# A change to a kernel

A Trainium2 kernel in Tile for eight cores. Each change is traced through the code before it is run; then its result is given, and at the end why.

## The inputs

From the reference program:

~~~python
kernel_name = 'mk_xattn_ffn_d1_seqx_r8_110481'
~~~

The reference program's inputs, by name, type and shape, before any split over the cores:

~~~text
x: bfloat16 [2, 512, 128]
ctx_1024: bfloat16 [2, 77, 128]
L0_xattn_W_q: bfloat16 [128, 1024]
L0_xattn_W_kv: bfloat16 [128, 2048]
L0_xattn_W_out: bfloat16 [1024, 128]
L0_xattn_ln_gamma: bfloat16 [128]
L0_xattn_ln_beta: bfloat16 [128]
L0_ffn_Wg: bfloat16 [128, 8]
L0_ffn_bg: bfloat16 [8]
L0_ffn_W1: bfloat16 [8, 128, 512]
L0_ffn_b1: bfloat16 [8, 512]
L0_ffn_W3: bfloat16 [8, 128, 512]
L0_ffn_b3: bfloat16 [8, 512]
L0_ffn_W2: bfloat16 [8, 512, 128]
L0_ffn_b2: bfloat16 [8, 128]
~~~

## The kernel

This version passes the check below.

~~~python
import concourse.bass as bass
from concourse import mybir
BF = mybir.dt.bfloat16
FH = mybir.dt.float16
F32 = mybir.dt.float32
ALU = mybir.AluOpType
ACT = mybir.ActivationFunctionType
AX = mybir.AxisListType
ET = mybir.EngineType
EPS = 1e-5
E = 8
def input_shard_spec():
    return {
        "x": ("core_a", ("core_b", "hbm"), None),
        "ctx_1024": ("core_a", None, None),
    }
def kernel(tc, ins, outs):
    nc = tc.nc
    out = outs[0]
    v, s, t, g = nc.vector, nc.scalar, nc.tensor, nc.gpsimd
    with tc.sbuf_pool(name="sb", bufs=1) as P, tc.sbuf_pool(name="wk", bufs=4) as K, \
            tc.psum_pool(name="ps", bufs=1) as PS, \
            tc.manual_schedule(engines={ET.PE, ET.Activation, ET.DVE, ET.Pool, ET.SP}):
        B = PS.tile([128, 8, 512], F32, name="banks")
        ones = P.tile([128, 128], BF, name="ones")
        v.memset(ones[:], 1.0)
        def dummy(n):
            for _ in range(n):
                t.matmul(B[:, 7, 0:128], ones[:], ones[:], start=True, stop=True)
        x = P.tile([128, 128], BF, name="x")
        ctx = P.tile([77, 128], BF, name="ctx")
        gb = P.tile([2, 128], BF, name="gb")
        wq = P.tile([128, 1024], BF, name="wq")
        wk = P.tile([128, 1024], BF, name="wk")
        wv = P.tile([128, 1024], BF, name="wv")
        wo = P.tile([128, 8, 128], BF, name="wo")
        wg = P.tile([128, E], BF, name="wg")
        bg = P.tile([1, E], BF, name="bg")
        b1 = P.tile([E, 512], BF, name="b1")
        b3 = P.tile([E, 512], BF, name="b3")
        b2 = P.tile([E, 128], BF, name="b2")
        nc.sync.dma_start(out=x[:], in_=ins["x"][0])
        nc.scalar.dma_start(out=gb[0:1, :], in_=ins["L0_xattn_ln_gamma"][None, :])
        nc.scalar.dma_start(out=ctx[:], in_=ins["ctx_1024"][0])
        nc.scalar.dma_start(out=gb[1:2, :], in_=ins["L0_xattn_ln_beta"][None, :])
        nc.sync.dma_start(out=wk[:], in_=ins["L0_xattn_W_kv"][:, 0:1024])
        nc.sync.dma_start(out=wq[:], in_=ins["L0_xattn_W_q"][:, :])
        nc.sync.dma_start(out=wv[:], in_=ins["L0_xattn_W_kv"][:, 1024:2048])
        nc.sync.dma_start(out=b1[:], in_=ins["L0_ffn_b1"][:, :])
        nc.sync.dma_start(out=b3[:], in_=ins["L0_ffn_b3"][:, :])
        nc.sync.dma_start(out=wo[:], in_=ins["L0_xattn_W_out"].rearrange("(c p) d -> p c d", p=128))
        w1, w3, w2 = [], [], []
        for q in range(4):
            a1 = P.tile([128, 2, 512], BF, name=f"w1_{q}")
            a3 = P.tile([128, 2, 512], BF, name=f"w3_{q}")
            a2 = P.tile([128, 2, 4, 128], BF, name=f"w2_{q}")
            sl = slice(2 * q, 2 * q + 2)
            nc.sync.dma_start(out=a1[:], in_=ins["L0_ffn_W1"][sl].rearrange("e p f -> p e f"))
            nc.sync.dma_start(out=a3[:], in_=ins["L0_ffn_W3"][sl].rearrange("e p f -> p e f"))
            if q == 0:
                nc.sync.dma_start(out=wg[:], in_=ins["L0_ffn_Wg"][:, :])
                nc.sync.dma_start(out=bg[:], in_=ins["L0_ffn_bg"][None, :])
                nc.sync.dma_start(out=b2[:], in_=ins["L0_ffn_b2"][:, :])
            nc.sync.dma_start(out=a2[:], in_=ins["L0_ffn_W2"][sl].rearrange("e (p c) d -> p e c d", c=4))
            for i in range(2):
                w1.append(a1[:, i, :])
                w3.append(a3[:, i, :])
                w2.append(a2[:, i, :, :])
        s.preload_act_table_set("natural_log_exp_and_others")
        ident = P.tile([128, 128], BF, name="ident")
        idf = P.tile([128, 128], F32, name="idf")
        onef = P.tile([128, 128], F32, name="onef")
        idh = P.tile([128, 128], FH, name="idh")
        eps1 = P.tile([128, 1], F32, name="eps1")
        eps2 = P.tile([128, 1], F32, name="eps2")
        g.affine_select(out=ident[:], in_=ones[:], pattern=[[-1, 128]], compare_op=ALU.is_equal,
                        fill=0.0, base=0, channel_multiplier=1)
        g.memset(eps1[:], EPS * EPS)
        g.memset(eps2[:], EPS)
        g.tensor_copy(out=idh[:], in_=ident[:])
        g.memset(onef[:], 1.0)
        g.affine_select(out=idf[:], in_=onef[:], pattern=[[-1, 128]], compare_op=ALU.is_equal,
                        fill=0.0, base=0, channel_multiplier=1)
        V = P.tile([77, 16, 65], FH, name="V")
        g.memset(V[:, :, 64:65], 1.0)
        def lnstats(src, eps, mul):
            st = K.tile([128, 6], F32, name="st")
            mv = K.tile([128, 2], F32, name="mv")
            ll = K.tile([128, 1], F32, name="ll")
            rs = K.tile([128, 1], F32, name="rs")
            v.bn_stats(out=st[:], in_=src)
            v.bn_aggr(out=mv[:], in_=st[:])
            s.activation(out=ll[:], in_=mv[:, 1:2], func=ACT.Ln, scale=mul, bias=eps[:])
            s.activation(out=rs[:], in_=ll[:], func=ACT.Exp, scale=-0.5)
            return mv, rs
        def lnapply(src, dst, mv, rs):
            v.tensor_scalar(out=dst, in0=src, scalar1=mv[:, 0:1], scalar2=rs[:], op0=ALU.subtract, op1=ALU.mult)
        dummy(18)
        xn = P.tile([128, 128], FH, name="xn")
        mv, rs = lnstats(x[:], eps1, 1.0 + EPS)
        t.matmul(B[:, 7, 128:205], ctx[:], ident[0:77, 0:77], start=True, stop=True)
        ctxT = P.tile([128, 77], BF, name="ctxT")
        v.tensor_copy(out=ctxT[:], in_=B[:, 7, 128:205])
        dummy(4)
        lnapply(x[:], xn[:], mv, rs)
        gbT = P.tile([128, 2], F32, name="gbT")
        t.matmul(B[:, 7, 208:210], gb[:], ident[0:2, 0:2], start=True, stop=True)
        s.copy(out=gbT[:], in_=B[:, 7, 208:210])
        t.matmul(B[:, 7, 256:384], xn[:], idh[:], start=True, stop=True)
        xnT = P.tile([128, 128], FH, name="xnT")
        v.tensor_scalar(out=xnT[:], in0=B[:, 7, 256:384], scalar1=gbT[:, 0:1], scalar2=gbT[:, 1:2], op0=ALU.mult, op1=ALU.add)
        kT = P.tile([128, 8, 77], FH, name="kT")
        qT = P.tile([128, 8, 128], FH, name="qT")
        def bk(i, n=4, w=128):
            return B[:, i, 0:n * w].rearrange("p (c j) -> p c j", c=n)
        for h in range(2):
            for c in range(4):
                cc = 4 * h + c
                t.matmul(bk(h, 4, 77)[:, c, :], wk[:, cc * 128:(cc + 1) * 128], ctxT[:], start=True, stop=True)
        s.copy(out=kT[:, 0:4, :], in_=bk(0, 4, 77))
        s.copy(out=kT[:, 4:8, :], in_=bk(1, 4, 77))
        dummy(2)
        for h in range(2):
            for c in range(4):
                cc = 4 * h + c
                t.matmul(bk(2 + h)[:, c, :], wq[:, cc * 128:(cc + 1) * 128], xnT[:], start=True, stop=True)
        v.tensor_scalar(out=qT[:, 0:4, :], in0=bk(2), scalar1=0.125, scalar2=None, op0=ALU.mult)
        s.mul(out=qT[:, 4:8, :], in_=bk(3), mul=0.125)
        sb = (0, 2)
        stb = (4, 0)
        nm = P.tile([128, 4, 2, 2], BF, name="nm")
        pT = P.tile([77, 4, 2, 2, 128], FH, name="pT")
        def scores(h):
            for c in range(4):
                for par in range(2):
                    rows = slice(64 * par, 64 * par + 64)
                    t.matmul(bk(sb[h] + par, 4, 77)[:, c, :], qT[rows, 4 * h + c, :], kT[rows, 4 * h + c, :],
                             start=True, stop=True)
        def scoresT(h):
            for c in range(4):
                for par in range(2):
                    rows = slice(64 * par, 64 * par + 64)
                    t.matmul(bk(stb[h] + par)[0:77, c, :], kT[rows, 4 * h + c, :], qT[rows, 4 * h + c, :],
                             start=(c == 0), stop=False, skip_group_check=True)
        def rowmax(i):
            h, cp = divmod(i, 2)
            v.tensor_reduce(out=nm[:, i, :, :],
                            in_=B[:, sb[h]:sb[h] + 2, 154 * cp:154 * cp + 154].rearrange("p a (c j) -> p a c j", c=2),
                            axis=AX.X, op=ALU.max, negate=True)
        def expo(i):
            h, cp = divmod(i, 2)
            for ci in range(2):
                for par in range(2):
                    t.matmul(bk(stb[h] + par)[0:77, 2 * cp + ci, :], nm[:, i, par, ci:ci + 1].to_broadcast([128, 77]),
                             ident[:], start=False, stop=True, skip_group_check=True)
            s.activation(out=pT[:, i, :, :, :],
                         in_=B[0:77, stb[h]:stb[h] + 2, 256 * cp:256 * cp + 256].rearrange("p a (c j) -> p a c j", c=2),
                         func=ACT.Exp)
        oh = P.tile([128, 8, 128], FH, name="oh")
        ol = P.tile([128, 8, 128], FH, name="ol")
        us = {}
        pob = (2, 3, 4, 5)
        pub = (6, 6, 2, 3)
        puo = (0, 256, 0, 0)
        py = B[:, 0, 0:128]
        def attnv(i):
            po = bk(pob[i], 4, 65)
            for ci in range(2):
                for par in range(2):
                    t.matmul(po[:, 2 * ci + par, :], pT[:, i, par, ci, :], V[:, 2 * (2 * i + ci) + par, :],
                             start=True, stop=True)
        def norm(i):
            po = bk(pob[i], 4, 65)
            ri = K.tile([128, 4, 1], F32, name="ri")
            us[i] = K.tile([128, 4, 64], F32, name="u")
            v.reciprocal(out=ri[:], in_=po[:, :, 64:65])
            v.tensor_tensor(out=us[i][:], in0=po[:, :, 0:64], in1=ri[:].to_broadcast([128, 4, 64]), op=ALU.mult)
        def pu(i):
            return B[:, pub[i], puo[i]:puo[i] + 256].rearrange("p (c j) -> p c j", c=2)
        def utrans(i):
            for ci in range(2):
                t.transpose(pu(i)[:, ci, :], us[i][:, 2 * ci:2 * ci + 2, :].rearrange("p a d -> p (a d)"), idf[:])
        def ohi(i):
            s.copy(out=oh[:, 2 * i:2 * i + 2, :], in_=pu(i))
        def olo(i):
            v.tensor_tensor(out=ol[:, 2 * i:2 * i + 2, :], in0=pu(i), in1=oh[:, 2 * i:2 * i + 2, :], op=ALU.subtract)
        def outproj(i, src):
            for ci in range(2):
                c = 2 * i + ci
                t.matmul(py, src[:, c, :], wo[:, c, :], start=(c == 0 and src is oh), stop=(c == 7 and src is ol),
                         skip_group_check=True)
        def vproj(h):
            t.matmul(B[0:77, 6, :], ctxT[:], wv[:, 512 * h:512 * h + 512], start=True, stop=True)
            s.copy(out=V[:, 8 * h:8 * h + 8, 0:64], in_=B[0:77, 6, :].rearrange("p (a d) -> p a d", d=64))
        bs = P.tile([128, 2, 64], BF, name="bs")
        bb = P.tile([128, 128], BF, name="bb")
        def biasrows1():
            for k, b in enumerate((b1, b3)):
                for c in range(4):
                    o = 128 + 32 * k + 8 * c
                    t.matmul(B[:, 7, o:o + 8], b[:, c::4], ident[0:E, 0:E], start=True, stop=True)
            v.tensor_copy(out=bs[:], in_=B[:, 7:8, 128:192].to_broadcast([128, 2, 64]))
        def biasrows2():
            t.matmul(B[:, 7, 256:384], bs[:].rearrange("p a b -> p (a b)"), ident[:], start=True, stop=True)
            v.tensor_copy(out=bb[:], in_=B[:, 7, 256:384])
        scores(0)
        scores(1)
        rowmax(0)
        rowmax(1)
        scoresT(0)
        vproj(0)
        vproj(1)
        rowmax(2)
        rowmax(3)
        expo(0)
        expo(1)
        biasrows1()
        scoresT(1)
        biasrows2()
        expo(2)
        attnv(0)
        norm(0)
        expo(3)
        attnv(1)
        utrans(0)
        norm(1)
        ohi(0)
        olo(0)
        attnv(2)
        utrans(1)
        norm(2)
        ohi(1)
        outproj(0, oh)
        olo(1)
        attnv(3)
        outproj(0, ol)
        utrans(2)
        norm(3)
        ohi(2)
        outproj(1, oh)
        utrans(3)
        outproj(1, ol)
        olo(2)
        ohi(3)
        outproj(2, oh)
        outproj(2, ol)
        olo(3)
        outproj(3, oh)
        dummy(3)
        outproj(3, ol)
        x2 = P.tile([128, 128], F32, name="x2")
        v.tensor_tensor(out=x2[:], in0=py, in1=x[:], op=ALU.add)
        def hb(e, k):
            return bk(2 * (e % 3) + k)
        def bias(e, r=0):
            for k in range(2):
                j = 32 * (2 * r + k)
                rows = slice(j, j + 32)
                sel = ident[rows, j:j + 32].rearrange("p (c e) -> p c e", e=E)[:, :, e:e + 1]
                t.matmul(hb(e, k), bb[rows, :], sel.to_broadcast([32, 4, 128]), start=True, stop=True)
        xm = P.tile([128, 128], F32, name="xm")
        mv, rs = lnstats(x2[:], eps2, 1.0)
        bias(0, 0)
        bias(1, 1)
        bias(2, 0)
        dummy(4)
        lnapply(x2[:], xm[:], mv, rs)
        t.transpose(B[:, 7, 256:384], xm[:], idf[:])
        xT = P.tile([128, 128], FH, name="xT")
        xL = P.tile([128, 128], FH, name="xL")
        v.tensor_copy(out=xT[:], in_=B[:, 7, 256:384])
        v.tensor_tensor(out=xL[:], in0=B[:, 7, 256:384], in1=xT[:], op=ALU.subtract)
        hTs = {}
        sls = {}
        cw = P.tile([128, E], F32, name="cw")
        acc = P.tile([128, 128], F32, name="acc")
        mine = P.tile([128, 128], BF, name="mine")
        def layer1(e):
            for k, w in enumerate((w1[e], w3[e])):
                for c in range(4):
                    t.matmul(hb(e, k)[:, c, :], w[:, c::4], xT[:], start=False, stop=True, skip_group_check=True)
            sls[e] = K.tile([128, 4, 128], BF, name="sl")
            s.activation(out=sls[e][:], in_=hb(e, 0), func=ACT.Silu)
        def mult(e):
            hTs[e] = K.tile([128, 4, 128], BF, name="hT")
            v.tensor_tensor(out=hTs[e][:], in0=hb(e, 1), in1=sls[e][:], op=ALU.mult)
        def y(e):
            return B[:, 6, 128 * (e % 4):128 * (e % 4) + 128]
        def layer2(e):
            for c in range(4):
                t.matmul(y(e), hTs[e][:, c, :], w2[e][:, c, :], start=(c == 0), stop=(c == 3))
        def combine(e):
            dst = mine if e == E - 1 else acc
            v.scalar_tensor_tensor(out=dst[:], in0=y(e), scalar=cw[:, e:e + 1], in1=acc[:], op0=ALU.mult, op1=ALU.add)
        m8 = P.tile([128, E], F32, name="m8")
        mh = P.tile([128, 1], F32, name="mh")
        th = P.tile([128, E], F32, name="th")
        nu = P.tile([128, E], F32, name="nu")
        de = P.tile([128, E], F32, name="de")
        ex = P.tile([128, E], F32, name="ex")
        ms = P.tile([128, E], F32, name="ms")
        sm = P.tile([128, 1], F32, name="sm")
        sa = P.tile([128, 1], F32, name="sa")
        rc = P.tile([128, 1], F32, name="rc")
        pl = B[:, 7, 128:136]
        layer1(0)
        t.matmul(pl, xT[:], wg[:], start=True, stop=False)
        t.matmul(pl, xL[:], wg[:], start=False, stop=False)
        t.matmul(pl, ones[0:1, :], bg[:], start=False, stop=True)
        v.max(out=m8[:], in_=pl)
        v.tensor_scalar(out=mh[:], in0=m8[:, 0:1], scalar1=-0.5, scalar2=None, op0=ALU.mult)
        mult(0)
        layer1(1)
        s.activation(out=th[:], in_=pl, func=ACT.Tanh, scale=0.5, bias=mh[:])
        g.tensor_scalar(out=nu[:], in0=th[:], scalar1=1.0, scalar2=None, op0=ALU.add)
        v.tensor_scalar(out=de[:], in0=th[:], scalar1=-1.0, scalar2=1.0, op0=ALU.mult, op1=ALU.add)
        v.reciprocal(out=de[:], in_=de[:])
        mult(1)
        layer1(2)
        v.tensor_tensor(out=ex[:], in0=nu[:], in1=de[:], op=ALU.mult)
        v.tensor_reduce(out=sa[:], in_=ex[:], axis=AX.X, op=ALU.add)
        v.scalar_tensor_tensor(out=ms[:], in0=pl, scalar=m8[:, 1:2], in1=ex[:], op0=ALU.is_ge, op1=ALU.mult, accum_out=sm[:])
        layer2(0)
        bias(3)
        layer1(3)
        mult(2)
        v.scalar_tensor_tensor(out=sm[:], in0=sa[:], scalar=1e-6, in1=sm[:], op0=ALU.mult, op1=ALU.add)
        v.reciprocal(out=rc[:], in_=sm[:])
        v.tensor_scalar(out=cw[:], in0=ms[:], scalar1=rc[:], scalar2=None, op0=ALU.mult)
        layer2(1)
        bias(4)
        layer1(4)
        mult(3)
        cT = P.tile([E, 128], BF, name="cT")
        t.transpose(B[0:E, 7, 256:384], cw[:], idf[:])
        s.copy(out=cT[:], in_=B[0:E, 7, 256:384])
        layer2(2)
        bias(5)
        layer1(5)
        t.matmul(B[:, 7, 384:512], cT[:], b2[:], start=True, stop=True)
        mult(4)
        v.tensor_tensor(out=acc[:], in0=B[:, 7, 384:512], in1=x2[:], op=ALU.add)
        combine(0)
        layer2(3)
        bias(6)
        layer1(6)
        combine(1)
        mult(5)
        combine(2)
        layer2(4)
        bias(7)
        layer1(7)
        combine(3)
        mult(6)
        layer2(5)
        combine(4)
        mult(7)
        layer2(6)
        combine(5)
        dummy(4)
        layer2(7)
        combine(6)
        combine(7)
        every = P.tile([64, 8, 2, 128], BF, name="every")
        with tc.collective(replica_groups=[list(range(8))], shared_outs=[every[:]], sems=1) as cc:
            (recv,) = cc.sems
            cc.remote_dma_broadcast_einops(every[:], mine[:], remote_sem=recv, repeat="R (p t) f -> S p R t f",
                                           sizes={"p": 64, "t": 2})
            cc.wait_inc(recv, 16, acquire=[every[:]])
        nc.sync.dma_start(out=out.rearrange("b s d -> (b s) d").rearrange("(r p t) f -> p r t f", r=8, t=2), in_=every[:])
~~~

## The check

Each version is built for the chip and then run in the instruction-level simulator with its race detector on. The run must end, and the outputs must be finite and agree with the reference within bounds. A version can fail by a data race, a semaphore race, a deadlock, NaN or inf, wrong values, a read of memory that it has not written, or a refusal by the build. The simulator fills memory that was never written with NaN and refuses most reads of bytes that still belong to an earlier tile. Tile gives a tile its slot at its first write; tiles of one tag take their slots in the order in which the code first writes them, while other ready work may be reordered; a deadlock over slots is found when the kernel is built.

## Change 1, to the kernel above

~~~diff
--- before.py
+++ after.py
@@ -24,9 +24,9 @@
         B = PS.tile([128, 8, 512], F32, name="banks")
         ones = P.tile([128, 128], BF, name="ones")
         v.memset(ones[:], 1.0)
-        def dummy(n):
+        def dummy(n, bank=7):
             for _ in range(n):
-                t.matmul(B[:, 7, 0:128], ones[:], ones[:], start=True, stop=True)
+                t.matmul(B[:, bank, 0:128], ones[:], ones[:], start=True, stop=True)
         x = P.tile([128, 128], BF, name="x")
         ctx = P.tile([77, 128], BF, name="ctx")
         gb = P.tile([2, 128], BF, name="gb")
@@ -41,7 +41,7 @@
         b2 = P.tile([E, 128], BF, name="b2")
         nc.sync.dma_start(out=x[:], in_=ins["x"][0])
         nc.scalar.dma_start(out=gb[0:1, :], in_=ins["L0_xattn_ln_gamma"][None, :])
-        nc.scalar.dma_start(out=ctx[:], in_=ins["ctx_1024"][0])
+        nc.sync.dma_start(out=ctx[:], in_=ins["ctx_1024"][0])
         nc.scalar.dma_start(out=gb[1:2, :], in_=ins["L0_xattn_ln_beta"][None, :])
         nc.sync.dma_start(out=wk[:], in_=ins["L0_xattn_W_kv"][:, 0:1024])
         nc.sync.dma_start(out=wq[:], in_=ins["L0_xattn_W_q"][:, :])
@@ -116,58 +116,56 @@
         for h in range(2):
             for c in range(4):
                 cc = 4 * h + c
-                t.matmul(bk(h, 4, 77)[:, c, :], wk[:, cc * 128:(cc + 1) * 128], ctxT[:], start=True, stop=True)
-        s.copy(out=kT[:, 0:4, :], in_=bk(0, 4, 77))
-        s.copy(out=kT[:, 4:8, :], in_=bk(1, 4, 77))
+                t.matmul(bk(4 + h, 4, 77)[:, c, :], wk[:, cc * 128:(cc + 1) * 128], ctxT[:], start=True, stop=True)
+        s.copy(out=kT[:, 0:4, :], in_=bk(4, 4, 77))
+        s.copy(out=kT[:, 4:8, :], in_=bk(5, 4, 77))
         dummy(2)
         for h in range(2):
             for c in range(4):
                 cc = 4 * h + c
-                t.matmul(bk(2 + h)[:, c, :], wq[:, cc * 128:(cc + 1) * 128], xnT[:], start=True, stop=True)
-        v.tensor_scalar(out=qT[:, 0:4, :], in0=bk(2), scalar1=0.125, scalar2=None, op0=ALU.mult)
-        s.mul(out=qT[:, 4:8, :], in_=bk(3), mul=0.125)
-        sb = (0, 2)
-        stb = (4, 0)
-        nm = P.tile([128, 4, 2, 2], BF, name="nm")
-        pT = P.tile([77, 4, 2, 2, 128], FH, name="pT")
+                t.matmul(bk(h)[:, c, :], wq[:, cc * 128:(cc + 1) * 128], xnT[:], start=True, stop=True)
+        v.tensor_scalar(out=qT[:, 0:4, :], in0=bk(0), scalar1=0.125, scalar2=None, op0=ALU.mult)
+        s.mul(out=qT[:, 4:8, :], in_=bk(1), mul=0.125)
+        sb = (2, 3, 0, 1)
+        stb = (4, 5, 6, 3)
+        nm = P.tile([128, 4, 4], BF, name="nm")
+        pT = P.tile([77, 4, 4, 128], FH, name="pT")
+        def paired(h, fn):
+            seen = set()
+            for flip in range(2):
+                for ci in range(2):
+                    for par in range(2):
+                        i = 2 * h + (par ^ flip)
+                        fn(i, ci, par, slice(64 * par, 64 * par + 64), i not in seen)
+                        seen.add(i)
         def scores(h):
+            def one(i, ci, par, rows, first):
+                t.matmul(bk(sb[i], 4, 77)[:, 2 * ci + par, :], qT[rows, 2 * i + ci, :], kT[rows, 2 * i + ci, :],
+                         start=True, stop=True)
+            paired(h, one)
+        def scoresT(h):
+            def one(i, ci, par, rows, first):
+                t.matmul(bk(stb[i])[0:77, 2 * ci + par, :], kT[rows, 2 * i + ci, :], qT[rows, 2 * i + ci, :],
+                         start=first, stop=False, skip_group_check=True)
+            paired(h, one)
+        def rowmax(i):
+            v.tensor_reduce(out=nm[:, i, :], in_=bk(sb[i], 4, 77), axis=AX.X, op=ALU.max, negate=True)
+        def expo(i):
             for c in range(4):
-                for par in range(2):
-                    rows = slice(64 * par, 64 * par + 64)
-                    t.matmul(bk(sb[h] + par, 4, 77)[:, c, :], qT[rows, 4 * h + c, :], kT[rows, 4 * h + c, :],
-                             start=True, stop=True)
-        def scoresT(h):
-            for c in range(4):
-                for par in range(2):
-                    rows = slice(64 * par, 64 * par + 64)
-                    t.matmul(bk(stb[h] + par)[0:77, c, :], kT[rows, 4 * h + c, :], qT[rows, 4 * h + c, :],
-                             start=(c == 0), stop=False, skip_group_check=True)
-        def rowmax(i):
-            h, cp = divmod(i, 2)
-            v.tensor_reduce(out=nm[:, i, :, :],
-                            in_=B[:, sb[h]:sb[h] + 2, 154 * cp:154 * cp + 154].rearrange("p a (c j) -> p a c j", c=2),
-                            axis=AX.X, op=ALU.max, negate=True)
-        def expo(i):
-            h, cp = divmod(i, 2)
-            for ci in range(2):
-                for par in range(2):
-                    t.matmul(bk(stb[h] + par)[0:77, 2 * cp + ci, :], nm[:, i, par, ci:ci + 1].to_broadcast([128, 77]),
-                             ident[:], start=False, stop=True, skip_group_check=True)
-            s.activation(out=pT[:, i, :, :, :],
-                         in_=B[0:77, stb[h]:stb[h] + 2, 256 * cp:256 * cp + 256].rearrange("p a (c j) -> p a c j", c=2),
-                         func=ACT.Exp)
+                t.matmul(bk(stb[i])[0:77, c, :], nm[:, i, c:c + 1].to_broadcast([128, 77]), ident[:],
+                         start=False, stop=True, skip_group_check=True)
+            s.activation(out=pT[:, i, :, :], in_=bk(stb[i])[0:77], func=ACT.Exp)
         oh = P.tile([128, 8, 128], FH, name="oh")
         ol = P.tile([128, 8, 128], FH, name="ol")
         us = {}
-        pob = (2, 3, 4, 5)
-        pub = (6, 6, 2, 3)
-        puo = (0, 256, 0, 0)
-        py = B[:, 0, 0:128]
+        pob = (0, 1, 4, 5)
+        pub = (2, 6, 0, 1)
+        py = B[:, 7, 0:128]
         def attnv(i):
             po = bk(pob[i], 4, 65)
             for ci in range(2):
                 for par in range(2):
-                    t.matmul(po[:, 2 * ci + par, :], pT[:, i, par, ci, :], V[:, 2 * (2 * i + ci) + par, :],
+                    t.matmul(po[:, 2 * ci + par, :], pT[:, i, 2 * ci + par, :], V[:, 2 * (2 * i + ci) + par, :],
                              start=True, stop=True)
         def norm(i):
             po = bk(pob[i], 4, 65)
@@ -176,7 +174,7 @@
             v.reciprocal(out=ri[:], in_=po[:, :, 64:65])
             v.tensor_tensor(out=us[i][:], in0=po[:, :, 0:64], in1=ri[:].to_broadcast([128, 4, 64]), op=ALU.mult)
         def pu(i):
-            return B[:, pub[i], puo[i]:puo[i] + 256].rearrange("p (c j) -> p c j", c=2)
+            return B[:, pub[i], 0:256].rearrange("p (c j) -> p c j", c=2)
         def utrans(i):
             for ci in range(2):
                 t.transpose(pu(i)[:, ci, :], us[i][:, 2 * ci:2 * ci + 2, :].rearrange("p a d -> p (a d)"), idf[:])
@@ -190,8 +188,9 @@
                 t.matmul(py, src[:, c, :], wo[:, c, :], start=(c == 0 and src is oh), stop=(c == 7 and src is ol),
                          skip_group_check=True)
         def vproj(h):
-            t.matmul(B[0:77, 6, :], ctxT[:], wv[:, 512 * h:512 * h + 512], start=True, stop=True)
-            s.copy(out=V[:, 8 * h:8 * h + 8, 0:64], in_=B[0:77, 6, :].rearrange("p (a d) -> p a d", d=64))
+            b = (7, 2)[h]
+            t.matmul(B[0:77, b, :], ctxT[:], wv[:, 512 * h:512 * h + 512], start=True, stop=True)
+            s.copy(out=V[:, 8 * h:8 * h + 8, 0:64], in_=B[0:77, b, :].rearrange("p (a d) -> p a d", d=64))
         bs = P.tile([128, 2, 64], BF, name="bs")
         bb = P.tile([128, 128], BF, name="bb")
         def biasrows1():
@@ -209,17 +208,17 @@
         rowmax(1)
         scoresT(0)
         vproj(0)
-        vproj(1)
         rowmax(2)
         rowmax(3)
         expo(0)
         expo(1)
+        vproj(1)
+        scoresT(1)
+        expo(2)
         biasrows1()
-        scoresT(1)
-        biasrows2()
-        expo(2)
         attnv(0)
         norm(0)
+        biasrows2()
         expo(3)
         attnv(1)
         utrans(0)
@@ -246,12 +245,12 @@
         outproj(2, ol)
         olo(3)
         outproj(3, oh)
-        dummy(3)
+        dummy(3, 3)
         outproj(3, ol)
         x2 = P.tile([128, 128], F32, name="x2")
         v.tensor_tensor(out=x2[:], in0=py, in1=x[:], op=ALU.add)
         def hb(e, k):
-            return bk(2 * (e % 3) + k)
+            return bk((2 + 2 * (e % 3) + k) % 6)
         def bias(e, r=0):
             for k in range(2):
                 j = 32 * (2 * r + k)
@@ -263,13 +262,13 @@
         bias(0, 0)
         bias(1, 1)
         bias(2, 0)
-        dummy(4)
+        dummy(4, 6)
         lnapply(x2[:], xm[:], mv, rs)
-        t.transpose(B[:, 7, 256:384], xm[:], idf[:])
+        t.transpose(B[:, 6, 0:128], xm[:], idf[:])
         xT = P.tile([128, 128], FH, name="xT")
         xL = P.tile([128, 128], FH, name="xL")
-        v.tensor_copy(out=xT[:], in_=B[:, 7, 256:384])
-        v.tensor_tensor(out=xL[:], in0=B[:, 7, 256:384], in1=xT[:], op=ALU.subtract)
+        v.tensor_copy(out=xT[:], in_=B[:, 6, 0:128])
+        v.tensor_tensor(out=xL[:], in0=B[:, 6, 0:128], in1=xT[:], op=ALU.subtract)
         hTs = {}
         sls = {}
         cw = P.tile([128, E], F32, name="cw")
@@ -285,7 +284,7 @@
             hTs[e] = K.tile([128, 4, 128], BF, name="hT")
             v.tensor_tensor(out=hTs[e][:], in0=hb(e, 1), in1=sls[e][:], op=ALU.mult)
         def y(e):
-            return B[:, 6, 128 * (e % 4):128 * (e % 4) + 128]
+            return B[:, 6 + e % 2, 0:128]
         def layer2(e):
             for c in range(4):
                 t.matmul(y(e), hTs[e][:, c, :], w2[e][:, c, :], start=(c == 0), stop=(c == 3))
@@ -341,10 +340,10 @@
         mult(4)
         v.tensor_tensor(out=acc[:], in0=B[:, 7, 384:512], in1=x2[:], op=ALU.add)
         combine(0)
+        combine(1)
         layer2(3)
         bias(6)
         layer1(6)
-        combine(1)
         mult(5)
         combine(2)
         layer2(4)
~~~

### Trace

1. The hunks, in order.
 - `dummy(n, bank=7)`: the filler matmul may now target another bank, columns 0:128.
 - `ctx` load: moved from the scalar queue to the sync queue.
 - kT projections move from banks 0,1 to 4,5. qT projections move from 2,3 to 0,1.
 - `sb`, `stb`, `nm`, `pT`, `paired`, `scores`, `scoresT`, `rowmax`, `expo`: one bank per group i, four heads per bank.
 - `pob`, `pub`, `py`: new banks; `puo` is gone and `py` is in bank 7.
 - `attnv` and `pu`: indices follow the new shapes.
 - `vproj`: banks 7 and 2 instead of 6.
 - Call order of vproj(1), scoresT(1), expo(2), biasrows1/2 altered.
 - `dummy(3, 3)`; `hb` starts at bank 2; `dummy(4, 6)`; the xm transpose goes to bank 6.
 - `y(e)`: from four column slots of bank 6 to `B[:, 6 + e % 2, 0:128]`.
 - `combine(1)` moved before `layer2(3)`.

2. Does the `ctx` queue matter? The matmul reading `ctx[:]` still depends on that tile, and the dependency is on the DMA that wrote it. Only arrival time changes.

3. Do the new group indices agree? For i=2, ci=1, par=0: `qT[rows, 5, :]` with rows 0:64 is head 10. It goes to column 2 of the bank, `nm[:, 2, 2]`, `pT[:, 2, 2, :]`, and `V[:, 2 * (2 * 2 + 1) + 0, :]`, which is head 10. For i=0, ci=0, par=1: head 1, column 1, V index 1. Last, i=3, ci=1, par=1: chunk 7, head 15, column 3, V index 15. Exp input `bk(stb[i])[0:77]` is [77, 4, 128], equal to `pT[:, i, :, :]`. The indices agree.

4. Accumulation bits in `scoresT`. For h=0 the trips are: (i0, par0, start), (i1, par1, start), (i0, ci1, par0), (i1, ci1, par1), then flip: (i1, ci0, par0), (i0, ci0, par1), (i1, ci1, par0), (i0, ci1, par1). Each bank gets exactly one `start=first`, on its first trip. Later trips write columns whose bits are clear, so they overwrite; `expo` then adds `-max` with `start=False`. The logic holds if matmuls land in issue order.

5. Does one bank now get two row tiles? Before, `par` chose the bank, so rows 0:64 and rows 64:128 never shared one. Now at the flip boundary (i1, rows 64:128) is followed by (i1, rows 0:64), both into bank 3 in `scores(0)` and bank 5 in `scoresT(0)`. The Trainium skill's PSUM page says different row tiles may not access one bank at the same time, and that software must order them. Nothing but queue order stands between the two. In-order start and completion does not rule out an overlap of a few nanoseconds. The alternation keeps the pairs meant to run together on different banks, so the exposure is chiefly at the boundary and depends on timing. A possible bank conflict stays open.

6. Reuse of banks in attention. Banks 0,1: qT evacuation, then `scores(1)`, `rowmax(2)`/`rowmax(3)`, `attnv(0)`/`attnv(1)`, `norm`, then `utrans(2)`/`utrans(3)`: each reader precedes the next writer in the text. Bank 2: `rowmax(0)`, then vproj(1) and its copy, then `utrans(0)`. Bank 3: `rowmax(1)`, `scoresT(1)`, `expo(3)`, then `dummy(3, 3)`. Banks 4,5: kT copies, `scoresT(0)`, `expo(0)`/`expo(1)`, `attnv(2)`/`attnv(3)`. Bank 6: `scoresT(1)` for i=2, `expo(2)`, `utrans(1)`, `olo(1)`, `dummy(4, 6)`. These orders preserve the values.

7. Can something clear the bits of `py` in bank 7 midway? `outproj(0, oh)` starts it with c=0. Until `outproj(3, ol)` the other TensorE targets are banks 0, 1, 5 and 6, plus bank 3 by the filler. vproj(0), biasrows1 and biasrows2 all precede it in the text. The filler's `bank` argument is what protects the sum here.

8. V completeness: `attnv(0)` and `attnv(1)` use heads 0–7 from vproj(0); heads 8–15 come from vproj(1), which is issued before `attnv(2)`. Column 64 is the Pool memset. Closed.

9. FFN banks: `hb` gives e=0: 2,3; e=1: 4,5; e=2: 0,1; e=3: 2,3. The `bias` calls put row tiles 0 and 32 (or 64 and 96) into separate banks. `bias(2, 0)` writes banks 0,1 after `olo(2)` and `olo(3)`. The xm transpose in bank 6 is read by xT and xL before `layer2(0)`. These close.

10. Bank 7 in the FFN: `pl` at 128:136 is complete before `layer2(1)` writes 0:128. A start clears bits and not data, so `pl` survives. The cw transpose at 256:384 and the b2 product at 384:512 likewise leave y(1)'s data in 0:128.

11. Is each `y(e)` read before it is overwritten? y(0) and y(2) are both `B[:, 6, 0:128]`; y(1) and y(3) are both bank 7, 0:128. The TensorE order is `layer2(0)`, `layer2(1)`, `layer2(2)`, b2, `layer2(3)`. The combines come in the text as
 `layer2(2)`, `bias(5)`, `layer1(5)`, the b2 matmul, `mult(4)`, the `acc` add, `combine(0)`, `combine(1)`, `layer2(3)`.
 So `layer2(2)`, with `start=(c == 0)`, overwrites y(0) while no `combine(0)` has yet been written. When `combine(0)` reads `y(0)` it depends on the most recent writer in the text, which is `layer2(2)`. It computes `acc + cw[:, 0] * y(2)`.
 Before the change y(0) was at columns 0:128 and y(2) at 256:384, so the delay was harmless.

12. Do the later slots suffer too? `combine(1)` now precedes `layer2(3)`. `combine(2)` precedes `layer2(4)`, `combine(3)` precedes `layer2(5)`, `combine(4)` precedes `layer2(6)`, `combine(5)` precedes `layer2(7)`; then 6 and 7. Only expert 0 is lost. Nothing waits in a circle, since `layer2(2)` has no unread-consumer dependency.

13. Does it reach the output? `cw` is nonzero for tokens whose gate `is_ge` the second maximum, so tokens that choose expert 0 take expert 2's product under expert 0's weight. With eight experts and two chosen, that is about a quarter of the tokens if routing is even. The values are finite, and `mine` is broadcast to every core unchanged in form.

14. Weighing. The loss of y(0) follows from the text order and is met on every schedule: finite but wrong outputs. The row-tile overlap in `scores`/`scoresT` comes earlier in time but needs two matmuls to overlap at the flip boundary, so it is only possible. The forecast is wrong values from `combine(0)` reading y(2), with a bank conflict as the alternative.

Verdict before the run: it gives wrong values (chance of passing: 4 in 100).

### Result

The version failed with a data race.

~~~text
concourse.bass_interp.WorkerRaceCondition: Worker process crashed during simulation: 1 (exit code 1), 2 (exit code 1), 3 (exit code 1), 4 (exit code 1), 5 (exit code 1), 6 (exit code 1), 7 (exit code 1), 8 (exit code 1)
Worker 1 raised bass_rust.PsumBankConflict: PSUM bank conflict (core 0): PE WRITE(banks_105) and the earlier PE WRITE(banks_105) both use PSUM bank 3, partitions 0-31, and nothing orders them: the earlier instruction is PE instruction #94 and engine PE is only synchronized with PE instructions through #78. PSUM collision: two Tensor Engine matmuls from different row tiles (stationary operands at SBUF partitions 64 and 0, tiling mode 64x128) write the same PSUM bank quadrant (partitions 0-127 and 0-127) without ordering. The PE array runs different row tiles of one tiling mode concurrently; on  [cut]
Prior Instruction I-246 :  PE Matmult out=[dt.float32@banks_105_set+1767:[[4096, 128], [1, 77]]] in=[dt.float16@kT_213_set+39655:[[616, 64], [1, 77]], dt.float16@qT_214_set+65920:[[1024, 64], [1, 128]]] start_tensor_calc=True stop_tensor_calc=True tile_size=(64, 128) tile_position=(64, 0) ldweights=False  layer=timed_kernel
Current Instruction I-247 :  PE Matmult out=[dt.float32@banks_105_set+1536:[[4096, 128], [1, 77]]] in=[dt.float16@kT_213_set+154:[[616, 64], [1, 77]], dt.float16@qT_214_set+256:[[1024, 64], [1, 128]]] start_tensor_calc=True stop_tensor_calc=True tile_size=(64, 128) tile_position=(0, 0) ldweights=False  layer=timed_kernel
Prior Instruction Traceback:
File "kernel.py", line 205, in kernel
scores(0)
File "kernel.py", line 145, in scores
paired(h, one)
File "kernel.py", line 139, in paired
fn(i, ci, par, slice(64 * par, 64 * par + 64), i not in seen)
File "kernel.py"
~~~

## Trying a fix

Step 5: in `scores(0)`, I-246 (instruction #94, rows 64, offset 1767) and I-247 (rows 0, offset 1536) share bank 3, with PE synchronized only through #78. The repair gives each bank one `par`. Step 11's loss of y(0) is mended by moving `combine(0)` before `layer2(2)`.

~~~diff
--- before.py
+++ after.py
@@ -132,20 +132,16 @@
         pT = P.tile([77, 4, 4, 128], FH, name="pT")
         def paired(h, fn):
-            seen = set()
-            for flip in range(2):
-                for ci in range(2):
-                    for par in range(2):
-                        i = 2 * h + (par ^ flip)
-                        fn(i, ci, par, slice(64 * par, 64 * par + 64), i not in seen)
-                        seen.add(i)
+            for c in range(4):
+                for par in range(2):
+                    fn(2 * h + par, c, slice(64 * par, 64 * par + 64))
         def scores(h):
-            def one(i, ci, par, rows, first):
-                t.matmul(bk(sb[i], 4, 77)[:, 2 * ci + par, :], qT[rows, 2 * i + ci, :], kT[rows, 2 * i + ci, :],
+            def one(i, c, rows):
+                t.matmul(bk(sb[i], 4, 77)[:, c, :], qT[rows, 4 * h + c, :], kT[rows, 4 * h + c, :],
                          start=True, stop=True)
             paired(h, one)
         def scoresT(h):
-            def one(i, ci, par, rows, first):
-                t.matmul(bk(stb[i])[0:77, 2 * ci + par, :], kT[rows, 2 * i + ci, :], qT[rows, 2 * i + ci, :],
-                         start=first, stop=False, skip_group_check=True)
+            def one(i, c, rows):
+                t.matmul(bk(stb[i])[0:77, c, :], kT[rows, 4 * h + c, :], qT[rows, 4 * h + c, :],
+                         start=(c == 0), stop=False, skip_group_check=True)
             paired(h, one)
         def rowmax(i):
@@ -166,5 +162,5 @@
             for ci in range(2):
                 for par in range(2):
-                    t.matmul(po[:, 2 * ci + par, :], pT[:, i, 2 * ci + par, :], V[:, 2 * (2 * i + ci) + par, :],
+                    t.matmul(po[:, 2 * ci + par, :], pT[:, 2 * (i // 2) + par, 2 * (i % 2) + ci, :], V[:, 2 * (2 * i + ci) + par, :],
                              start=True, stop=True)
         def norm(i):
@@ -334,11 +330,11 @@
         t.transpose(B[0:E, 7, 256:384], cw[:], idf[:])
         s.copy(out=cT[:], in_=B[0:E, 7, 256:384])
+        t.matmul(B[:, 7, 384:512], cT[:], b2[:], start=True, stop=True)
+        v.tensor_tensor(out=acc[:], in0=B[:, 7, 384:512], in1=x2[:], op=ALU.add)
+        combine(0)
         layer2(2)
         bias(5)
         layer1(5)
-        t.matmul(B[:, 7, 384:512], cT[:], b2[:], start=True, stop=True)
         mult(4)
-        v.tensor_tensor(out=acc[:], in0=B[:, 7, 384:512], in1=x2[:], op=ALU.add)
-        combine(0)
         combine(1)
         layer2(3)
~~~

Every scores bank now receives one row tile, four heads of one parity, and `attnv` picks both parities of its chunks from `pT`. Both needed `expo` calls precede each `attnv`. `combine(0)` reads y(0) before `layer2(2)` replaces it, with `acc` ready. The new risk is a wrong head index or an unseen bank pairing in the later code; the former checks out for all sixteen heads, so a pass is likely. Chance of passing: 90 in 100.

The patched version passed the check.

The run confirms that no row-tile conflict and no wrong value remains under the check; the patched version was not run on a chip. The patch cures both faults. Among the dependencies it adds, `attnv(0)` now needs `expo(0)` and `expo(1)`, not one alone, and `layer2(2)` waits for `combine(0)`. The `combine(0)` move and the regrouping were run only together, so neither is proven alone.

## Why change 1 failed

The rule is in the message and in the Trainium skill's PSUM page: different row tiles may not access one PSUM bank at once, and software must order them. Queue order does not. Before the change `bk(sb[h] + par, 4, 77)` and `bk(stb[h] + par)` gave each row half its own bank.

The hazard is real on a chip: that page reports error 1004 measured for such writes at 4 or more fp32 columns, and these have 77.

The second fault has its own rule: a reader takes the last write before it in the text, so every `combine(e)` must stand before the next `layer2` on the same slot.

The trace in hindsight. Step 5 found the exact pair, then weakened it: "A possible bank conflict stays open." Step 14 ranked it below the lost y(0) because it "needs two matmuls to overlap". The check reports accesses that nothing orders; it needs no observed overlap. Nor is the exposure "chiefly at the boundary": every write of the second flip meets first-flip writes of the other row half in its bank, with only queue order between. With only queue order between the trips the fault was certain, and `scores(0)` comes long before `combine(0)`.

The second fault, steps 11 to 13, stands by the code. The first run stopped before reaching it, and the try mended it in the same patch, so no run showed it.

Step 7 lists bank 6 among targets during the `py` sum. `utrans(1)` is issued before `outproj(0, oh)`, so only banks 0, 1, 5 and the filler's 3 apply; its conclusion holds.

To carry over. When matmuls on partial row ranges are regrouped over PSUM banks, list the row tile, the tiling mode, the bank and the 32-partition quadrants of each write: two row tiles of one tiling mode that write the same quadrant of one bank with only queue order between them are a reported conflict, whatever the timing.
